# A change to a kernel

A Trainium2 kernel in raw Bass. Each change is traced through the code before it is run; then its result is given, and at the end why.

## The inputs

From the reference program:

~~~python
kernel_name = 'mk_flamingo_gated_d4_seqx_r8_8ae23c'
~~~

The reference program's inputs, by name, type and shape:

~~~text
x: float32 [128, 64, 128]
ctx_1024: float32 [128, 64, 128]
mask_BxS_ik0: int32 [128, 64]
mask_Bx1xSxS2_ik1: int32 [128, 1, 64, 64]
mask_BxS2_ik1: int32 [128, 64]
g_xattn: float32 [4]
g_ffn: float32 [4]
L0_xattn_igate_w: float32 [8, 384]
L0_xattn_igate_b: float32 [8]
L0_xattn_fgate_w: float32 [8, 384]
L0_xattn_fgate_b: float32 [8]
L0_xattn_norm_w: float32 [128]
L0_ffn_w1_w: float32 [512, 128]
L0_ffn_w1_s: float32 [512]
L0_ffn_w2_w: float32 [512, 128]
L0_ffn_w2_s: float32 [512]
L0_ffn_h1_w: float32 [512, 512]
L0_ffn_h1_s: float32 [512]
L0_ffn_h2_w: float32 [512, 512]
L0_ffn_h2_s: float32 [512]
L0_ffn_w3_w: float32 [128, 512]
L0_ffn_w3_s: float32 [128]
L1_xattn_wq: float32 [128, 128]
L1_xattn_bq: float32 [128]
L1_xattn_wk: float32 [128, 128]
L1_xattn_bk: float32 [128]
L1_xattn_wv: float32 [128, 128]
L1_xattn_bv: float32 [128]
L1_xattn_wo: float32 [128, 128]
L1_xattn_bo: float32 [128]
L1_ffn_w_gate: float32 [384, 128]
L1_ffn_w_up: float32 [384, 128]
L1_ffn_w_down: float32 [128, 384]
L2_xattn_W_out: float32 [128, 128]
L2_xattn_b_out: float32 [128]
L2_ffn_Wg: float32 [8, 128, 128]
L2_ffn_Wu: float32 [8, 128, 128]
L2_ffn_Wd: float32 [8, 128, 128]
L2_ffn_Wr: float32 [128, 8]
L2_ffn_temperature: float32 [1]
L3_xattn_Wq_w: float32 [128, 128]
L3_xattn_Wq_b: float32 [128]
L3_xattn_Wk_w: float32 [128, 128]
L3_xattn_Wk_b: float32 [128]
L3_ffn_wqkv: float32 [2, 128, 1536]
L3_ffn_q_scale: float32 [2, 64]
L3_ffn_k_scale: float32 [2, 64]
L3_ffn_wo: float32 [2, 512, 128]
L3_ffn_ln_g: float32 [2, 128]
L3_ffn_ln_b: float32 [2, 128]
L3_ffn_w1: float32 [2, 128, 682]
L3_ffn_b1: float32 [2, 682]
L3_ffn_w2: float32 [2, 341, 128]
L3_ffn_b2: float32 [2, 128]
~~~

## The kernel

This version passes the check below. Parts that the changes do not touch are left out, as marked.

~~~python
from contextlib import ExitStack
import numpy as np
import concourse.bass as bass
from concourse import mybir
F32 = mybir.dt.float32
BF16 = mybir.dt.bfloat16
I32 = mybir.dt.int32
I16 = mybir.dt.int16
U16 = mybir.dt.uint16
ALU = mybir.AluOpType
ACT = mybir.ActivationFunctionType
AX = mybir.AxisListType.X
P = 128
S = 64
NB = 128
NT = NB * S // P
PAIRS = NT // 2
CH = 512
NCH = NB * S // CH
CHUNK_PAIRS = NCH // 2
TPC = CH // P
NEG = -1e30
ROUND = 12582912.0
def past(n):
    return n + 1
class Stage:
# ... lines 27 to 35 left out
    def sb(self, name, shape, dt=F32):
        return self.stack.enter_context(self.nc.sbuf_tensor(f"{self.name}_{name}", list(shape), dt))
    def two(self, name, shape, dt=F32):
        return [self.sb(f"{name}{j}", shape, dt) for j in range(2)]
    def sem(self, name):
        self.sems.append(self.nc.alloc_semaphore(f"{self.name}_{name}"))
        return self.sems[-1]
    def counter(self, name, start=1):
        sem = self.sem(name)
        self.nc.sync.sem_inc(sem, start)
        return sem
    def sem2(self, name):
        return [self.counter(f"{name}{j}") for j in range(2)]
def at(it, j, lag, work, pairs=PAIRS):
    pair, j = it + (j + lag) // 2, (j + lag) % 2
# ... lines 51 to 53 left out
    for it in (-1, 0):
# ... lines 55 to 59 left out
    for it in (pairs - 1, pairs):
# ... lines 61 to 64 left out
def done(it, j, back=0):
# ... lines 66 to 69 left out
def at4(it, j, lag, work, quads=QUADS):
# ... lines 71 to 74 left out
    for it in (-1, 0):
# ... lines 76 to 80 left out
    for it in (quads - 1, quads):
        for j in range(4):
            step(it, j)
def setup(nc, m, d):
    LOADS = 4
    part = NT // LOADS
# ... lines 87 to 96 left out
            def _(sp):
                for n in range(LOADS):
                    tiles = slice(n * part, n * part + part)
                    sp.dma_start(m.X[:, tiles, :], d["x"][:, tiles, :]).then_inc(x_in[n], 16)
            @block.scalar
            def _(act):
                for tile, src in consts:
                    act.dma_start(tile[:], src).then_inc(loaded, 16)
                act.wait_ge(loaded, n_loads)
                act.activation(m.tanh_g[:], m.gates[:], ACT.Tanh)
                act.copy(m.ident_bf[:], m.ident[:])
                act.copy(m.causal_bf[:], m.causal[:])
                act.wait_ge(filled, 1)
            @block.vector
            def _(dve):
                dve.memset(m.ones_row[:], 1.0).then_inc(filled, 1)
                for n in range(LOADS):
                    dve.wait_ge(x_in[n], 16)
                    with dve.Fori(n * part // TPC, (n + 1) * part // TPC) as it:
                        for t in range(TPC):
                            dve.bn_stats(m.S6[:, it * TPC + t, :], m.X[:, it * TPC + t, :])
# ... lines 118 to 138 left out
            def _(act):
                act.wait_ge(step, 3)
                act.activation(delta[:], spread[:], ACT.Sqrt).then_inc(rooted, 1)
def normed(dve, m, dst, t, src=None):
    src = m.X if src is None else src
# ... lines 144 to 149 left out
def repeat_heads(ap, h):
    return ap[:, None, :].broadcast_to([ap.shape[0], h, ap.shape[1]])
def gated_memory(nc, m, d):
    H, W = 8, 16
    SUPERS = NCH // 4
    WIDE = 4 * P
    with Stage(nc, "gates") as st:
# ... lines 157 to 172 left out
        gate = [[m.A_all[:, (2 + n) * CH:(3 + n) * CH] for n in range(2)], [m.B[0][:, n * CH:n * CH + CH] for n in range(2)]]
# ... lines 174 to 179 left out
        with nc.Block() as block:
# ... lines 181 to 183 left out
                    sp.dma_start(tile[:], d[src]).then_inc(e["weights"], 16)
# ... lines 185 to 201 left out
            def _(pool):
                pool.memset(m.vd[:, :, :, W:W + 1], 1.0)
                for c in range(NCH):
                    tiles = slice(c * TPC, c * TPC + TPC)
                    pool.wait_ge(e["averaged"], c + 1)
                    pool.tensor_tensor(m.vd[:, tiles].rearrange("p t h w -> p (t h) w")[:, :, 0:W], by_head(rows[c % 2][:]),
                                       spread_heads(mean[c % 2][:], W), ALU.subtract).then_inc(e["centered"], 1)
                for half in range(2):
                    pool.wait_ge(m.mask_in, half * 32 + 32)
                    pool.tensor_scalar(m.masks[:, half * NT // 2:(half + 1) * NT // 2], m.mask_raw[:], 0, -1e20,
                                       ALU.is_equal, ALU.mult).then_inc(e["masked"], 1)
            @block.vector
            def _(dve):
# ... lines 215 to 252 left out
                dve.wait_ge(e["weights"], 64)
# ... lines 254 to 273 left out
                dve.tensor_tensor(by_row[:], bias[:].rearrange("p (n h) -> p n h", n=2),
                                  m.head_row[:, None, :].broadcast_to([P, 2, H]), ALU.mult).then_inc(e["bias_spread"], 1)
# ... lines 276 to 282 left out
                for n in range(NCH + 4):
# ... lines 284 to 287 left out
                    s, part = divmod(n - 4, 4)
# ... lines 289 to 294 left out
                dve.wait_ge(e["scaled"], 16)
# ... lines 296 to 299 left out
            def _(act):
# ... lines 301 to 316 left out
                for n in range(NCH + 4):
                    if n < NCH:
                        copy_x(n)
                    s, part = divmod(n - 4, 4)
# ... lines 321 to 325 left out
            def _(pe):
                def turn(c):
# ... lines 328 to 350 left out
                for n in range(NCH + 4):
                    if n < NCH:
                        turn(n)
                    s, part = divmod(n - 4, 4)
# ... lines 355 to 358 left out
    with Stage(nc, "memory") as st:
# ... lines 360 to 362 left out
        ctx_in, v_in = ([st.sem(f"{n}{j}") for j in range(4)] for n in ("ctx_in", "v_in"))
# ... lines 364 to 367 left out
        ssq, sums = st.sb("ssq", [P, NT, H]), st.sb("sums", [P, NT, H])
        den, root, error = (st.sb(n, [P, 4 * H]) for n in ("den", "root", "error"))
        seen, ready = st.sem("seen"), st.sem("ready")
        (spread, scored, exped, weighed, mixed, kept, reduced) = (
            st.counter(n, BEFORE) for n in ("spread", "scored", "exped", "weighed", "mixed", "kept", "reduced"))
# ... lines 373 to 391 left out
        with nc.Block() as block:
            @block.sync
            def _(sp):
                def load_ctx(it, j):
                    sp.wait_ge(scored, done(it, j, 4))
                    sp.dma_start(ctxT[j][:], d["ctxT"][it * 4 + j]).then_inc(ctx_in[j], 16)
                    sp.wait_ge(mixed, done(it, j, 4))
                    sp.dma_start(vd[j][:], m.vd[:, it * 4 + j]).then_inc(v_in[j], 16)
                def step(it, j):
                    at4(it, j, 4, load_ctx)
                steps_m(sp, step)
            @block.gpsimd
            def _(pool):
# ... lines 405 to 418 left out
                def apply(it, j):
# ... lines 420 to 423 left out
                    pool.tensor_tensor(heads, heads, spread_heads(root[:], W), ALU.mult).then_inc(scaled, 1)
                    pool.wait_ge(scaled, past(it + 1))
                    pool.sem_inc(seen, 1)
                    pool.tensor_tensor(u, u, repeat_heads(m.norm_w[:], 4), ALU.mult).then_inc(weighted, 1)
# ... lines 428 to 435 left out
            def _(dve):
                def weigh(it, j):
                    dve.wait_ge(scored, done(it, j))
                    dve.wait_ge(exped, done(it, j))
                    dve.wait_ge(mixed, done(it, j, 2))
# ... lines 441 to 468 left out
                def add(it, j):
                    xs = quad(m.X, it)
                    dve.wait_ge(weighted, past(it + 1))
                    dve.tensor_tensor(xs, xs, quad(m.xnT, it), ALU.add).then_inc(added, 1)
                def measure(it, j):
                    dve.wait_ge(added, past(it + 1))
                    for t in range(4):
                        dve.bn_stats(m.S6[:, it * 4 + t, :], m.X[:, it * 4 + t, :])
                dve.memset(cover[:], 0.0).then_inc(ready, 1)
                dve.tensor_copy(eye_bf[:], m.eye64[:])
                dve.wait_ge(ready, 1)
                for b in range(2):
                    r = slice(b * S, b * S + S)
                    last = dve.tensor_copy(cover[r, r], m.causal[r, :])
                last.then_inc(ready, 1)
# ... lines 484 to 496 left out
            def _(act):
# ... lines 498 to 501 left out
                def keep(it, j):
                    t = it * 4 + j
                    act.wait_ge(mixed, done(it, j))
                    act.wait_ge(reduced, done(it, j, 2))
                    act.activation(sq[j % 2][:], out[j % 2][:, :, 0:W], ACT.Square)
                    act.copy(sums[:, t, :], out[j % 2][:, :, W])
                    act.copy(m.xnT[:, t, :].rearrange("p (h w) -> p h w", h=H), out[j % 2][:, :, 0:W]).then_inc(kept, 1)
                def pick(it, j):
                    act.wait_ge(z_made, past(it))
                    act.copy(line_k[:], m.lines_k[:, bass.ds(it * P, P)]).then_inc(picked, 1)
                def invert(it, j):
                    act.wait_ge(capped, past(it + 1))
                    act.wait_ge(scaled, past(it))
                    act.activation(root[:], den[:], ACT.Ln).then_inc(logged, 1)
                    act.wait_ge(logged, past(it + 1))
                    act.activation(root[:], root[:], ACT.Exp, scale=-0.5).then_inc(rooted, 1)
# ... lines 518 to 527 left out
            def _(pe):
                def lines(it, j):
                    pe.wait_ge(exped, done(it, 3, 4))
                    for g in range(4):
                        pe.matmul(z[g], cover[:], repeat_heads(eye_bf[:], H), start=True, stop=False)
# ... lines 533 to 535 left out
                    for g in range(4):
                        r = slice(g * 32, g * 32 + 32)
                        for b in range(2):
                            c = slice(b * S, b * S + S)
# ... lines 540 to 542 left out
                def scores(it, j):
# ... lines 544 to 547 left out
                    for r in range(2):
                        for b in range(2):
                            rr, c = slice(r * S, r * S + S), slice(b * S, b * S + S)
# ... lines 551 to 553 left out
                def mix(it, j):
# ... lines 555 to 558 left out
                    for h in range(H):
                        for b in range(2):
                            r = slice(b * S, b * S + S)
                            last = pe.matmul(out[j % 2][r, h], cT[j % 2][r, h], vd[j][r, h],
                                             start=True, stop=True)
                    last.then_inc(mixed, 1)
                pe.wait_ge(ready, 2)
# ... lines 566 to 571 left out
def normed_chunk(dve, m, dst, first):
    for t in range(TPC):
        last = normed(dve, m, dst[:, t], first + t)
    return last
def feature_major(nc, m, name, dst, router=None, prefetch=()):
    with Stage(nc, name) as st:
        xn = st.two("xn", [P, TPC, P])
        xnT = st.two("xnT", [P, TPC, P]) if router else None
        normed_x, turned, copied, placed = (st.sem2(n) for n in ("normed_x", "turned", "copied", "placed"))
        routed, kept = st.sem2("routed"), st.sem2("kept")
        bank = [m.A[j][:, 0:CH].rearrange("p (t k) -> p t k", t=TPC) for j in range(2)]
        logits = [m.B[j][:, 0:TPC * 8].rearrange("p (t e) -> p t e", t=TPC) for j in range(2)]
        prefetched = st.sem("prefetched")
        with nc.Block() as block:
            @block.sync
            def _(sp):
                for tile, src in prefetch:
                    sp.dma_start(tile, src).then_inc(prefetched, 16)
                if prefetch:
                    sp.wait_ge(prefetched, 16 * len(prefetch))
            @block.vector
            def _(dve):
# ... lines 594 to 596 left out
                def keep(it, j):
                    dve.wait_ge(routed[j], past(it + 1))
                    dve.tensor_copy(router[1][:, bass.ds(it * 8 + 4 * j, TPC), :], logits[j]).then_inc(kept[j], 1)
# ... lines 600 to 605 left out
            def _(pe):
                def turn(it, j):
                    pe.wait_ge(normed_x[j], past(it + 1))
                    pe.wait_ge(copied[j], past(it))
                    for t in range(TPC):
                        last = pe.transpose(bank[j][:, t], xn[j][:, t], m.ident[:])
                    last.then_inc(turned[j], 1)
                def route(it, j):
                    pe.wait_ge(copied[j], past(it + 1))
                    pe.wait_ge(kept[j], past(it))
                    for t in range(TPC):
                        last = pe.matmul(logits[j][:, t], xnT[j][:, t], router[0][:], start=True, stop=True)
                    last.then_inc(routed[j], 1)
                def step(it, j):
                    at(it, j, 0, turn, CHUNK_PAIRS)
                    if router:
                        at(it, j, -1, route, CHUNK_PAIRS)
                steps(pe, step, CHUNK_PAIRS)
            @block.scalar
            def _(act):
                def copy_x(it, j):
                    act.wait_ge(turned[j], past(it + 1))
                    if router:
                        act.wait_ge(placed[j], past(it))
                        act.wait_ge(routed[j], past(it))
                        act.copy(xnT[j][:], bank[j]).then_inc(copied[j], 1)
                    else:
                        act.copy(dst[:, bass.ds(it * 8 + 4 * j, TPC), :], bank[j]).then_inc(copied[j], 1)
                def step(it, j):
                    at(it, j, 0, copy_x, CHUNK_PAIRS)
                steps(act, step, CHUNK_PAIRS)
            @block.gpsimd
            def _(pool):
                if router:
                    with pool.Fori(0, CHUNK_PAIRS) as it:
                        for j in range(2):
                            pool.wait_ge(copied[j], past(it + 1))
                            pool.tensor_copy(dst[:, bass.ds(it * 8 + 4 * j, TPC), :], xnT[j][:]).then_inc(placed[j], 1)
def add_tiles(dve, m, added, count, it, first, y):
    xs = m.X[:, bass.ds(first, TPC), :]
    dve.tensor_tensor(xs, xs, y, ALU.add).then_inc(added, 1)
    dve.wait_ge(added, past(count))
    for k in range(TPC):
# ... lines 649 to 655 stand in the diff
    h1, h2, w3 = sb("h1", [P, F, F * P]), sb("h2", [P, F, F * P]), sb("w3", [P, F, P])
    s = sb("s", [P, 4, F])
    s3 = sb("s3", [P, P])
    srcs = [(w1, "l0f_w1"), (w2, "l0f_w2"), (h1, "l0f_h1"), (h2, "l0f_h2"), (w3, "l0f_w3"), (s, "l0f_s"),
# ... lines 660 to 733 stand in the diff
    xnT = own.enter_context(nc.sbuf_tensor("l2f_xnT", [P, NT, P], F32))
    wr = own.enter_context(nc.sbuf_tensor("l2f_wr", [P, E], F32))
    mix = own.enter_context(nc.sbuf_tensor("l2f_mix", [P, NT, E], F32))
    temp = own.enter_context(nc.sbuf_tensor("l2f_temp", [P, 1], F32))
    lower_e = own.enter_context(nc.sbuf_tensor("l2f_lower_e", [P, E, E], F32))
    with Stage(nc, "l2f_in") as st:
        loaded = st.sem("loaded")
        with nc.Block() as block:
            @block.sync
            def _(sp):
                for tile, src in ((wr, "l2f_wr"), (temp, "l2f_temp"), (lower_e, "c_lower_e")):
                    sp.dma_start(tile[:], d[src]).then_inc(loaded, 16)
                sp.wait_ge(loaded, 48)
    wg, wu, wd = (own.enter_context(nc.sbuf_tensor(f"l2f_{n}", [P, E, P], F32)) for n in ("wg", "wu", "wd"))
    feature_major(nc, m, "l2f_turn", xnT, router=(wr, mix),
                  prefetch=[(wg[:], d["l2f_wg"]), (wu[:], d["l2f_wu"]), (wd[:], d["l2f_wd"])])
    with Stage(nc, "route") as st:
        inh, w, fb, mask, dist = (st.sb(n, [P, NT, E]) for n in ("inh", "w", "fb", "mask", "dist"))
        above, equal = st.sb("above", [P, NT, E, E]), st.sb("equal", [P, NT, E, E])
        total, none, some = st.sb("total", [P, NT]), st.sb("none", [P, NT]), st.sb("some", [P, NT])
        flat = lambda x: x[:].rearrange("p t e -> p (t e)")
        step, exped = st.sem("step"), st.sem("exped")
        with nc.Block() as block:
            @block.vector
            def _(dve):
                count = [0]
                def then(ins):
                    count[0] += 1
                    ins.then_inc(step, 1)
                    dve.wait_ge(step, count[0])
                then(dve.reciprocal(temp[:], temp[:]))
                then(dve.tensor_scalar(flat(mix), flat(mix), temp[:], None, ALU.mult))
                dve.wait_ge(exped, 1)
                then(dve.tensor_scalar(flat(inh), flat(inh), 1.0, None, ALU.add))
                then(dve.reciprocal(flat(inh), flat(inh)))
                then(dve.tensor_scalar(flat(mask), flat(inh), LOWER, None, ALU.is_ge))
                then(dve.scalar_tensor_tensor(flat(mask), flat(inh), UPPER, flat(mask), ALU.is_le, ALU.mult))
                then(dve.tensor_scalar(flat(inh), flat(inh), CENTER, None, ALU.subtract))
                then(dve.scalar_tensor_tensor(flat(dist), flat(inh), -1.0, flat(inh), ALU.mult, ALU.max))
# ... lines 773 to 798 left out
            def _(act):
                act.wait_ge(step, 2)
                act.activation(inh[:], mix[:], ACT.Exp, scale=-1.0).then_inc(exped, 1)
                act.wait_ge(step, 8)
                act.activation(w[:], dist[:], ACT.Exp, scale=-10.0).then_inc(exped, 1)
                act.activation(fb[:], dist[:], ACT.Exp, scale=-1.0 / 0.3).then_inc(exped, 1)
    with Stage(nc, "l2f") as st:
        gate, hid = st.two("gate", [P, 2, CH]), st.two("hid", [P, 2, CH])
        up, silued, hidden, down = (st.sem2(n) for n in ("up", "silued", "hidden", "down"))
        added = [st.counter(f"added{j}", TPC + 1) for j in range(2)]
        def used(experts):
            return (experts + 1) * TPC + 1
        bank = lambda j, e, n: (m.A, m.B)[e % 2][j][:, n * CH:n * CH + CH]
        with nc.Block() as block:
# ... lines 813 to 824 left out
            def _(pe):
                def expand(it, e, j):
                    x = xnT[:, bass.ds(it * 8 + 4 * j, TPC), :]
                    pe.wait_ge(added[j], used(it * E + e - 1))
                    pe.matmul(bank(j, e, 0), wg[:, e], x, start=True, stop=True)
                    pe.matmul(bank(j, e, 1), wu[:, e], x, start=True, stop=True).then_inc(up[j], 1)
                def contract(it, e, j):
                    pe.wait_ge(hidden[j], past(it * E + e + 1))
                    for t in range(TPC):
                        last = pe.matmul(bank(j, e, 0)[:, t * P:t * P + P],
                                         hid[j][:, e % 2, t * P:t * P + P], wd[:, e],
                                         start=True, stop=True)
                    last.then_inc(down[j], 1)
                def step(it, e):
                    if exists(it):
                        expand(it, e, 0)
                    if exists(before(it, e)[0]):
                        contract(*before(it, e), 1)
                    if exists(it):
                        expand(it, e, 1)
                        contract(it, e, 0)
                each_expert(pe, step)
            @block.scalar
            def _(act):
                with act.Fori(0, CHUNK_PAIRS) as it:
                    for e in range(E):
                        for j in range(2):
                            act.wait_ge(up[j], past(it * E + e + 1))
                            act.activation(gate[j][:, e % 2], bank(j, e, 0), ACT.Silu).then_inc(silued[j], 1)
            @block.vector
            def _(dve):
                def multiply(it, e, j):
                    dve.wait_ge(silued[j], past(it * E + e + 1))
                    dve.tensor_tensor(hid[j][:, e % 2], bank(j, e, 1), gate[j][:, e % 2], ALU.mult)\
                       .then_inc(hidden[j], 1)
                def add(it, e, j):
                    dve.wait_ge(down[j], past(it * E + e + 1))
                    dve.wait_ge(added[j], used(it * E + e))
                    for t in range(TPC):
                        tile = it * 8 + 4 * j + t
                        dve.scalar_tensor_tensor(m.X[:, tile, :], bank(j, e, 0)[:, t * P:t * P + P],
                                                 mix[:, tile, e:e + 1], m.X[:, tile, :],
                                                 ALU.mult, ALU.add).then_inc(added[j], 1)
                def measure(it, j):
                    dve.wait_ge(added[j], used(it * E + E))
# ... lines 870 to 872 left out
                def step(it, e):
                    if exists(it):
                        multiply(it, e, 0)
# ... lines 876 to 879 left out
                    if exists(it):
                        multiply(it, e, 1)
# ... lines 882 to 885 left out
def attention16(nc, m, d, name, projected, gate_at):
    H, W = 16, 8
    E, R = 4, 4
    G = H // 2
    NW = 2 * (W + 1)
    with Stage(nc, name) as st:
# ... lines 892 to 894 left out
        if projected:
# ... lines 896 to 899 left out
            scale = st.sb("scale", [P, NT])
# ... lines 901 to 904 left out
            xnT, kT = st.two("xnT", [P, P]), st.two("kT", [P, P])
        else:
            ctx2 = [st.sb(f"ctx2{j}", [P, 2, P]) for j in range(4)]
        xn, ctxT = st.two("xn", [P, P]), [st.sb(f"ctxT{j}", [P, P]) for j in range(4)]
        qT, kx = st.two("qT", [P, P]), st.two("kx", [P, 2, E, S])
        vd = [st.sb(f"vd{j}", [P, 2, G, 2, W + 1]) for j in range(4)]
        prob, pT = st.two("prob", [P, H, S]), st.two("pT", [P, G, P])
        top, inv = st.two("top", [P, R, E]), st.two("inv", [P, H])
        o, oT = st.two("o", [P, P]), st.two("oT", [P, P])
        loaded, masked, ones_set, biased, seen = (st.sem(n) for n in ("loaded", "masked", "ones_set", "biased", "seen"))
        ctx_in, ctx2_in = ([st.sem(f"{n}{j}") for j in range(4)] for n in ("ctx_in", "ctx2_in"))
        (normed_x, moved, turned, v_made, copied, q_made, k_set, q_set, spread, values, scored, max_done, shifted, exped, p_turned,
         p_copied, mixed, inverted, o_done, o_turned, o_copied, out_done, updated, added) = (
            st.counter(n, BEFORE) for n in (
                "normed_x", "moved", "turned", "v_made", "copied", "q_made", "k_set", "q_set", "spread", "values", "scored", "max_done",
                "shifted", "exped", "p_turned", "p_copied", "mixed", "inverted", "o_done", "o_turned", "o_copied",
                "out_done", "updated", "added"))
# ... lines 922 to 925 left out
        out = mixes[:, 0:G * NW].rearrange("p (h w) -> p h w", h=H)
# ... lines 927 to 932 left out
        with nc.Block() as block:
            @block.sync
            def _(sp):
                for tile, src in loads:
                    sp.dma_start(tile, src).then_inc(loaded, 16)
# ... lines 938 to 950 left out
            def _(pool):
                for j in range(4):
                    for b in range(2):
                        pool.tensor_copy(vd[j][:, b, :, :, W], repeat_heads(m.half[:], G)).then_inc(ones_set, 1)
# ... lines 955 to 964 left out
                def apart(it, j):
                    pool.wait_ge(ctx2_in[j], it * 32 + 32)
                    pool.wait_ge(mixed, done(it, j, 4))
# ... lines 968 to 985 left out
            def _(dve):
# ... lines 987 to 997 left out
                def outputs(it, j):
                    dve.wait_ge(mixed, done(it, j))
# ... lines 1000 to 1004 left out
                def update(it, j):
# ... lines 1006 to 1010 left out
                    dve.scalar_tensor_tensor(m.X[:, t, :], y_out, m.tanh_g[:, gate_at:gate_at + 1], m.X[:, t, :],
                                             ALU.mult, ALU.add).then_inc(added, 1)
                def measure(it, j):
                    t = it * 4 + j
                    dve.wait_ge(added, done(it, j))
# ... lines 1016 to 1043 left out
            def _(act):
                def copy_o(it, j):
# ... lines 1046 to 1049 left out
                    act.copy(oT[j % 2][:], turned_o).then_inc(o_copied, 1)
                def copy_p(it, j):
                    act.wait_ge(p_turned, done(it, j))
                    act.wait_ge(mixed, done(it, j, 2))
                    act.copy(pT[j % 2][:].rearrange("p g q -> p (g q)"), turned_p[:]).then_inc(p_copied, 1)
                def copy_x(it, j):
                    act.wait_ge(v_made, done(it, j))
                    act.wait_ge(q_made, done(it, j, 2))
                    act.copy(xnT[j % 2][:], x_in).then_inc(copied, 1)
# ... lines 1059 to 1061 left out
                def keep_v(it, j):
                    act.wait_ge(v_made, done(it, j))
                    act.wait_ge(mixed, done(it, j, 4))
# ... lines 1065 to 1068 left out
                def exps(it, j):
                    by = scale[:, bass.ds(it * 4 + j, 1)] if projected else float(P) ** -0.5
                    act.wait_ge(shifted, done(it, j))
                    act.activation(prob[j % 2][:], prob[j % 2][:], ACT.Exp, scale=by).then_inc(exped, 1)
                def set_q(it, j):
# ... lines 1074 to 1078 left out
                    else:
                        act.copy(qT[j % 2][:], x_in).then_inc(q_set, 1)
# ... lines 1081 to 1097 left out
            def _(pe):
# ... lines 1099 to 1112 left out
                def turn_o(it, j):
                    pe.wait_ge(o_done, done(it, j))
                    if not projected:
                        pe.wait_ge(added, done(it, j, 1))
# ... lines 1117 to 1125 left out
                def turn_x(it, j):
                    pe.wait_ge(normed_x, done(it, j))
                    pe.wait_ge(q_set, done(it, j, 1))
                    pe.wait_ge(added, done(it, j, 6) if not isinstance(it, int) else max(done(it, j, 6), BEFORE))
# ... lines 1130 to 1139 left out
                def project_q(it, j):
                    pe.wait_ge(copied, done(it, j))
                    pe.wait_ge(values, done(it, j))
                    pe.matmul(x_in, wq[:], xnT[j % 2][:], start=True, stop=True).then_inc(q_made, 1)
# ... lines 1144 to 1184 left out
def l3_xattn(nc, m, d, own):
    CQ = NCH // 4
    W = P + 1
    with Stage(nc, "l3x") as st:
# ... lines 1189 to 1192 left out
        xn, xnT, qT, kT = (st.two(n, [P, TPC, P]) for n in ("xn", "xnT", "qT", "kT"))
# ... lines 1194 to 1210 left out
        first = lambda it, j: it * 16 + TPC * j
# ... lines 1212 to 1230 left out
            def _(pool):
                pool.wait_ge(mask_in, 16)
                for c in range(NCH):
                    tiles = slice(c * TPC, c * TPC + TPC)
                    pool.tensor_scalar(factor[:, tiles], raw[:, tiles], float(P) ** -0.5, None, ALU.mult)
                    pool.tensor_scalar(extra[:, tiles], raw[:, tiles], 0, -1e9, ALU.is_equal, ALU.mult)\
                        .then_inc(factored, 1)
# ... lines 1238 to 1359 left out
def l1_ffn(nc, m, d, own):
    F, BLOCK, KINDS = 3, 32, 2
# ... lines 1362 to 1365 left out
    sb = lambda n, s, dt=F32: own.enter_context(nc.sbuf_tensor("l1f_" + n, s, dt))
# ... lines 1367 to 1398 left out
    with Stage(nc, "l1f") as st:
        loaded_w, started, step, ready = (st.sem(n) for n in ("loaded_w", "started", "step", "ready"))
# ... lines 1401 to 1406 left out
        made, seen = [st.counter(f"made{n}") for n in range(3)], [st.counter(f"seen{n}") for n in range(3)]
# ... lines 1408 to 1416 left out
        producted, rounded_o, unrounded_o, down, added = (
            st.sem2(n) for n in ("producted", "rounded_o", "unrounded_o", "down", "added"))
        with nc.Block() as block:
# ... lines 1420 to 1436 left out
            def _(dve):
                count = [0]
                def then(ins):
                    count[0] += 1
                    ins.then_inc(step, 1)
                    dve.wait_ge(step, count[0])
# ... lines 1443 to 1555 left out
                def multiply(it, j):
                    dve.wait_ge(rounded_o[j], past(it))
                    c = it * 2 + j
                    dve.tensor_tensor(prod[j], chunk_of(gateq, c), chunk_of(upq, c), ALU.mult)\
                       .then_inc(producted[j], 1)
# ... lines 1561 to 1575 left out
            def _(pool):
                blocks = lambda x: x.rearrange("p (n k) -> p n k", k=BLOCK)
                pool.wait_ge(w_scaled, 1)
                pool.tensor_tensor(blocks(q), blocks(w), spread_heads(inv, BLOCK), ALU.mult).then_inc(w_clipped, 1)
                pool.wait_ge(w_clipped, 1)
                pool.tensor_scalar(q, q, 7.0, -8.0, ALU.min, ALU.max).then_inc(w_clipped, 1)
                pool.wait_ge(w_rounded, 2)
                pool.tensor_tensor(blocks(q), blocks(q), spread_heads(big, BLOCK), ALU.mult).then_inc(w_made, 1)
# ... lines 1584 to 1647 left out
            def _(pe):
# ... lines 1649 to 1663 left out
                up = lambda o, dst, x: pe.matmul(dst, wT[:, o], x, start=True, stop=True)
                gate = lambda o, dst, x: pe.matmul(dst, wT[:, F + o], x, start=True, stop=True)
                def turn(it, j):
# ... lines 1667 to 1671 left out
                def expand(it, j):
# ... lines 1673 to 1709 left out
                def contract(it, j):
                    pe.wait_ge(unrounded_o[j], past(it + 1))
                    pe.wait_ge(added[j], past(it))
                    for t in range(TPC):
                        for o in range(F):
                            last = pe.matmul(m.A[j][:, t * P:t * P + P], oq[j][:, o * CH + t * P:o * CH + t * P + P],
                                             wT[:, 2 * F + o], start=(o == 0), stop=(o == F - 1))
                    last.then_inc(down[j], 1)
# ... lines 1718 to 1721 left out
INNER = HEADS3 * W3
HID3 = int(P * 4 * 2 / 3)
PARTS3 = [(n, min(P, HID3 - n)) for n in range(0, HID3, P)]
def local_attention(nc, m, d, y, layer):
    G = HEADS3 // 2
    with Stage(nc, f"la{layer}") as st:
# ... lines 1728 to 1730 left out
        by, by_swapped = st.sb("by", [P, 2, W3]), st.sb("by_swapped", [P, 2, W3])
# ... lines 1732 to 1735 left out
        sq, scaled, turned, sines = (st.two(n, [P, 2, INNER]) for n in ("sq", "scaled", "turned", "sines"))
# ... lines 1737 to 1743 left out
        loaded, ready, ones_set, tiles_free, lengths_seen = (
# ... lines 1745 to 1756 left out
        made, keyed, tried, used = m.A[0], m.A[1], m.B[0], m.B[1]
        banks = lambda x: x[:].rearrange("p (u c) -> p u c", u=2)
# ... lines 1759 to 1767 left out
        with nc.Block() as block:
# ... lines 1769 to 1886 left out
            def _(pool):
# ... lines 1888 to 1898 left out
                def scale(it, j):
# ... lines 1900 to 2006 left out
def gated_gelu(nc, m, d, y, layer):
    with Stage(nc, f"gg{layer}") as st:
        F = len(PARTS3)
        w1, w2 = st.sb("w1", [P, 2 * HID3]), st.sb("w2", [P, F, P])
# ... lines 2011 to 2021 left out
        gate, hid = st.two("gate", [P, F, CH]), st.two("hid", [P, F, CH])
        loaded, ready, zeroed, ones_set = (st.sem(n) for n in ("loaded", "ready", "zeroed", "ones_set"))
        h_in = [st.sem(f"h_in{j}") for j in range(2)]
        (stat, parts, terms, aggregated, rooted, normed_h, turned, copied, up, gelued, hidden, down, added) = (
            st.sem2(n) for n in ("stat", "parts", "terms", "aggregated", "rooted", "normed_h", "turned",
                                 "copied", "up", "gelued", "hidden", "down", "added"))
# ... lines 2028 to 2031 left out
        with nc.Block() as block:
            @block.sync
            def _(sp):
                for tile, src in loads:
                    sp.dma_start(tile, src).then_inc(loaded, 16)
                sp.wait_ge(zeroed, 2)
                with sp.Fori(0, CHUNK_PAIRS) as it:
                    for j in range(2):
                        ty = y[:, bass.ds(it * 8 + 4 * j, TPC), :]
                        sp.wait_ge(normed_h[j], past(it))
                        sp.dma_start(hs[j][:, :, 0:S], ty[:, :, 0:S]).then_inc(h_in[j], 16)
                        for b in range(0, P, S):
                            sp.dma_start(hs[j][b + 1:b + S, :, S:P], ty[b:b + S - 1, :, S:P]).then_inc(h_in[j], 16)
            @block.vector
            def _(dve):
# ... lines 2047 to 2070 left out
                def products(it, j, some):
# ... lines 2072 to 2096 left out
            def _(pool):
                pool.memset(half_power[:], -0.5).then_inc(ready, 1)
                pool.wait_ge(ready, 1)
                with pool.Fori(0, CHUNK_PAIRS) as it:
                    for j in range(2):
                        pool.wait_ge(aggregated[j], past(it + 1))
                        pool.wait_ge(normed_h[j], past(it))
                        pool.tensor_tensor(rstd[j][:], var[j][:], half_power[:], ALU.pow).then_inc(rooted[j], 1)
# ... lines 2105 to 2121 left out
            def _(pe):
                def turn(it, j):
# ... lines 2124 to 2127 left out
                def expand(it, j):
                    pe.wait_ge(copied[j], past(it + 1))
                    pe.wait_ge(added[j], past(it))
                    for o, (n, k) in enumerate(PARTS3):
                        if o >= 2:
                            pe.wait_ge(hidden[j], past(it * F + o - 1))
                        pe.matmul(up_bank(j, o)[0:k], w1[:, n:n + k], hT[j][:], start=True, stop=True)
                        pe.matmul(gate_bank(j, o)[0:k], w1[:, HID3 + n:HID3 + n + k], hT[j][:],
                                  start=True, stop=True).then_inc(up[j], 1)
                def contract(it, j):
                    pe.wait_ge(hidden[j], past(it * F + F))
                    for t in range(TPC):
                        dst = A1[j][:, t * P:t * P + P]
                        for o, (_, k) in enumerate(PARTS3):
                            k += (o == F - 1)
                            last = pe.matmul(dst, hid[j][0:k, o, t * P:t * P + P], w2[0:k, o],
                                             start=(o == 0), stop=(o == F - 1))
                    last.then_inc(down[j], 1)
# ... lines 2146 to 2156 left out
            def _(dve):
                with dve.Fori(0, NCH // 2) as it:
                    for t in range(2 * TPC):
                        normed(dve, m, y[:, it * 2 * TPC + t, :], it * 2 * TPC + t)
# ... lines 2161 to 2166 left out
            def _(dve):
                with dve.Fori(0, NCH) as it:
                    for xs, ys in ((m.X[:, bass.ds(it * TPC, TPC), :], y[:, bass.ds(it * TPC, TPC), :]),):
                        dve.scalar_tensor_tensor(xs, ys, m.tanh_g[:, 7:8], xs, ALU.mult, ALU.add)
class Memory:
    def __init__(self, nc, ctx):
        def sb(name, shape, dt=F32):
            return ctx.enter_context(nc.sbuf_tensor(name, list(shape), dt))
# ... lines 2175 to 2189 left out
        self.A_all = ctx.enter_context(nc.psum_tensor("A", [P, 2048], F32))
        self.A = [self.A_all[:, j * 1024:(j + 1) * 1024] for j in range(2)]
        self.B = [ctx.enter_context(nc.psum_tensor(f"B{j}", [P, 1024], F32)) for j in range(2)]
# ... lines 2193 to 2197 left out
            def _(sp):
                sp.dma_start(d["out"], m.X[:]).then_inc(stored, 16)
                sp.wait_ge(stored, 16)
# ... lines 2201 to 2211 left out
    sb = lambda n, s: own.enter_context(nc.sbuf_tensor(n, s, F32))
    m.xnT, m.vd = sb("xnT", [P, NT, P]), sb("vd", [P, NT, 8, 17])
# ... lines 2214 to 2234 left out
def rotary_tables():
# ... lines 2236 to 2241 left out
    scale = base[None, :] ** power[:, None]
    scale = np.concatenate([scale, scale], axis=-1)
    cos, sin = np.cos(freqs), np.sin(freqs)
    sin[:, :W3 // 2] *= f(-1.0)
    both = lambda t: np.ascontiguousarray(np.tile(np.stack([t * scale, t / scale], axis=1), (2, 1, 1)).astype(f))
# ... lines 2247 to 2322 left out
~~~

## The check

Each version is built for the chip and then run in the instruction-level simulator with its race detector on. The run must end, and the outputs must be finite and agree with the reference within bounds. A version can fail by a data race, a semaphore race, a deadlock, NaN or inf, wrong values, a read of memory that it has not written, or a refusal by the build. The simulator fills memory that was never written with NaN and refuses most reads of bytes that still belong to an earlier tile. The race detector takes semaphore waits and drains, with what follows from them, as order. Queue order serves between TensorE's matmuls and transposes, except in the row-tile case below; on another engine it does not order a compute instruction's write after an earlier compute instruction's read, whatever the distance. It also counts as data races, when nothing orders them, two engines on one PSUM bank and 32-partition quadrant, reads included; two matmuls from different row tiles of one tiling mode into one bank and quadrant; and two Pool instructions in which different Q7 cores both read or both write the same 16 partitions, the cores being counted from each operand's start partition. A wait on an engine's compute instruction covers its earlier compute instructions. Most reads of SBUF or PSUM bytes last written under another tensor's name are refused, padding included.

## Change 1, to the kernel above

~~~diff
--- before.py
+++ after.py
@@ -649,7 +649,7 @@
         last = dve.bn_stats(m.S6[:, first + k, :], m.X[:, first + k, :])
     return last
 def l0_ffn(nc, m, d, own):
-    F = 4
+    F, H = 4, CH // 2
     xnT = own.enter_context(nc.sbuf_tensor("l0f_xnT", [P, NT, P], F32))
     sb = lambda n, shape: own.enter_context(nc.sbuf_tensor(f"l0f_{n}", shape, F32))
     w1, w2 = sb("w1", [P, F * P]), sb("w2", [P, F * P])
@@ -660,74 +660,189 @@
             (s3, "l0f_s3")]
     feature_major(nc, m, "l0f_turn", xnT, prefetch=[(tile[:], d[src]) for tile, src in srcs])
     with Stage(nc, "l0f") as st:
-        gate, hid, mid, y = (st.two(n, [P, F, CH]) for n in ("gate", "hid", "mid", "y"))
-        scaled = st.sem("scaled")
-        up, silued, hidden, sum1, act1, sum2, act2 = (
-            st.sem2(n) for n in ("up", "silued", "hidden", "sum1", "act1", "sum2", "act2"))
-        down, scaled_y, added = st.sem2("down"), st.sem2("scaled_y"), st.sem2("added")
+        gate, hid, mid = (st.two(n, [P, F, CH]) for n in ("gate", "hid", "mid"))
+        y = st.two("y", [P, CH])
+        p1, u2, u4, u3 = (st.two(n, [P, 2, H]) for n in ("p1", "u2", "u4", "u3"))
+        mixed = [[st.sb(f"mixed{j}{n}", [P, 2, H]) for n in range(4)] for j in range(2)]
+        sums = [[st.sb(f"sums{n}{k}", [P, 2, 2 * P]) for k in range(5)] for n in range(2)]
+        z = gate
+        scaled, combined = st.sem("scaled"), st.sem("combined")
+        up, silued, hidden, down, scaled_y, added = (
+            st.sem2(n) for n in ("up", "silued", "hidden", "down", "scaled_y", "added"))
+        p1_kept, acted = st.sem2("p1_kept"), st.sem2("acted")
+        mixed_made = [st.sem2(f"t{n}_made") for n in (1, 3, 2, 4)]
+        products = [st.sem2(f"p{n}_ready") for n in (1, 6, 5, 7, 2, 3, 4)]
+        quarters = [st.sem2(f"{n}_made") for n in ("u2", "u4", "u3", "c22", "c11", "c12", "c21")]
         banks = [m.A[0][:, 0:CH], m.A[0][:, CH:2 * CH], m.B[0][:, 0:CH], m.B[0][:, CH:2 * CH]], \
                 [m.A[1][:, 0:CH], m.A[1][:, CH:2 * CH], m.B[1][:, 0:CH], m.B[1][:, CH:2 * CH]]
+        ALPHA, BETA, GAMMA, DELTA = range(4)
+        T1, T3, T2, T4 = range(4)
+        S1, S3, S2, S4, MINUS = range(5)
+        P1, P6, P5, P7, P2, P3, P4 = range(7)
+        U2, U4, U3, C22, C11, C12, C21 = range(7)
+        weight = lambda w, i, k: w[:, 2 * k:2 * k + 2, 2 * P * i:2 * P * i + 2 * P]
+        part = lambda x, k, t: x[:, 2 * k:2 * k + 2, H * t:H * t + H]
+        pair = lambda bank: bank.rearrange("p (o t) -> p o t", o=2)
         with nc.Block() as block:
+            @block.gpsimd
+            def _(pool):
+                count = [0]
+                def then(ins):
+                    count[0] += 1
+                    ins.then_inc(combined, 1)
+                    pool.wait_ge(combined, count[0])
+                for n, w in ((0, h1), (1, h2)):
+                    own_sums = sums[n]
+                    then(pool.tensor_tensor(own_sums[S1][:], weight(w, 1, 0), weight(w, 1, 1), ALU.add))
+                    then(pool.tensor_tensor(own_sums[S2][:], own_sums[S1][:], weight(w, 0, 0), ALU.subtract))
+                    then(pool.tensor_tensor(own_sums[S3][:], weight(w, 0, 0), weight(w, 1, 0), ALU.subtract))
+                    then(pool.tensor_tensor(own_sums[S4][:], weight(w, 0, 1), own_sums[S2][:], ALU.subtract))
+                    then(pool.tensor_scalar(own_sums[MINUS][:], weight(w, 1, 1), -1.0, None, ALU.mult))
             @block.tensor
             def _(pe):
+                def multiply(j, n, bank, weights, x):
+                    for o in range(2):
+                        for k in range(2):
+                            last = pe.matmul(bank[:, o * H:o * H + H], weights[:, k, o * P:o * P + P], x[:, k],
+                                             start=(k == 0), stop=(k == 1))
+                    last.then_inc(products[n][j], 1)
+                def expand(it, j):
+                    x = xnT[:, bass.ds(it * 8 + 4 * j, TPC), :]
+                    for o in range(F):
+                        if o == 0:
+                            pe.wait_ge(scaled_y[j], past(it))
+                        if o >= 2:
+                            pe.wait_ge(hidden[j], past(it * 4 + o - 1))
+                        c = slice(o * P, o * P + P)
+                        pe.matmul(banks[j][2 * (o % 2)], w1[:, c], x, start=True, stop=True)
+                        pe.matmul(banks[j][2 * (o % 2) + 1], w2[:, c], x, start=True, stop=True).then_inc(up[j], 1)
+                def middle(it, j, n, w, src):
+                    turn, bank, t, own_sums = it * 2 + n, banks[j], mixed[j], sums[n]
+                    if n == 0:
+                        pe.wait_ge(hidden[j], past(it * 4 + 4))
+                    else:
+                        pe.wait_ge(acted[j], past(it * 2 + 1))
+                    multiply(j, P1, bank[ALPHA], weight(w, 0, 0), part(src, 0, 0))
+                    pe.wait_ge(combined, 5 * n + 5)
+                    pe.wait_ge(mixed_made[T4][j], past(turn + 1))
+                    multiply(j, P6, bank[BETA], own_sums[S2], t[T2])
+                    multiply(j, P5, bank[GAMMA], own_sums[S1], t[T1])
+                    multiply(j, P7, bank[DELTA], own_sums[S3], t[T3])
+                    pe.wait_ge(p1_kept[j], past(turn + 1))
+                    multiply(j, P2, bank[ALPHA], weight(w, 0, 1), part(src, 1, 0))
+                    pe.wait_ge(quarters[U2][j], past(turn + 1))
+                    multiply(j, P3, bank[BETA], own_sums[S4], part(src, 1, 1))
+                    pe.wait_ge(quarters[U3][j], past(turn + 1))
+                    multiply(j, P4, bank[DELTA], own_sums[MINUS], t[T4])
+                def contract(it, j):
+                    pe.wait_ge(acted[j], past(it * 2 + 2))
+                    for t in range(TPC):
+                        for k in range(F):
+                            last = pe.matmul(banks[j][0][:, t * P:t * P + P], hid[j][:, k, t * P:t * P + P],
+                                             w3[:, k], start=(k == 0), stop=(k == F - 1))
+                    last.then_inc(down[j], 1)
                 with pe.Fori(0, NCH // 2) as it:
                     for j in range(2):
-                        x = xnT[:, bass.ds(it * 8 + 4 * j, TPC), :]
-                        for o in range(F):
-                            if o == 0:
-                                pe.wait_ge(scaled_y[j], past(it))
-                            if o >= 2:
-                                pe.wait_ge(hidden[j], past(it * 4 + o - 1))
-                            c = slice(o * P, o * P + P)
-                            pe.matmul(banks[j][2 * (o % 2)], w1[:, c], x, start=True, stop=True)
-                            pe.matmul(banks[j][2 * (o % 2) + 1], w2[:, c], x, start=True, stop=True)\
-                              .then_inc(up[j], 1)
-                    for weights, src, ready, done in ((h1, hid, hidden, sum1), (h2, mid, act1, sum2)):
+                        expand(it, j)
+                    for n, w, src in ((0, h1, hid), (1, h2, mid)):
                         for j in range(2):
-                            pe.wait_ge(ready[j], past(it * 4 + 4))
-                            for o in range(F):
-                                for k in range(F):
-                                    last = pe.matmul(banks[j][o], weights[:, k, o * P:o * P + P], src[j][:, k],
-                                                     start=(k == 0), stop=(k == F - 1))
-                                last.then_inc(done[j], 1)
+                            middle(it, j, n, w, src[j])
                     for j in range(2):
-                        pe.wait_ge(act2[j], past(it * 4 + 4))
-                        for t in range(TPC):
-                            for k in range(F):
-                                last = pe.matmul(banks[j][0][:, t * P:t * P + P], hid[j][:, k, t * P:t * P + P],
-                                                 w3[:, k], start=(k == 0), stop=(k == F - 1))
-                        last.then_inc(down[j], 1)
+                        contract(it, j)
             @block.scalar
             def _(act):
+                def middle(it, j, n, dst):
+                    turn = it * 2 + n
+                    act.wait_ge(products[P1][j], past(turn + 1))
+                    act.wait_ge(quarters[C11][j], past(turn))
+                    act.copy(p1[j][:], pair(banks[j][ALPHA])).then_inc(p1_kept[j], 1)
+                    for o in range(F):
+                        if o % 2 == 0:
+                            act.wait_ge(quarters[C21 if o else C12][j], past(turn + 1))
+                        last = act.activation(dst[j][:, o], z[j][:, o], ACT.Gelu, scale=s[:, n + 2, o:o + 1])
+                    last.then_inc(acted[j], 1)
                 with act.Fori(0, NCH // 2) as it:
                     for j in range(2):
                         for o in range(F):
                             act.wait_ge(up[j], past(it * 4 + o + 1))
                             act.activation(gate[j][:, o], banks[j][2 * (o % 2)], ACT.Silu, scale=s[:, 0, o:o + 1])\
                                .then_inc(silued[j], 1)
-                    for n, ready, dst, done in ((2, sum1, mid, act1), (3, sum2, hid, act2)):
+                    for n, dst in ((0, mid), (1, hid)):
                         for j in range(2):
-                            for o in range(F):
-                                act.wait_ge(ready[j], past(it * 4 + o + 1))
-                                act.activation(dst[j][:, o], banks[j][o], ACT.Gelu, scale=s[:, n, o:o + 1])\
-                                   .then_inc(done[j], 1)
+                            middle(it, j, n, dst)
             @block.vector
             def _(dve):
+                def hide(it, j, o):
+                    dve.wait_ge(silued[j], past(it * 4 + o + 1))
+                    dve.scalar_tensor_tensor(hid[j][:, o], banks[j][2 * (o % 2) + 1], s[:, 1, o:o + 1],
+                                             gate[j][:, o], ALU.mult, ALU.mult).then_inc(hidden[j], 1)
+                def combine(it, j, n, which):
+                    turn, t, src = it * 2 + n, mixed[j], (hid, mid)[n][j]
+                    if which == T1:
+                        if n == 0:
+                            dve.wait_ge(hidden[j], past(it * 4 + 4))
+                        else:
+                            dve.wait_ge(acted[j], past(it * 2 + 1))
+                        made = dve.tensor_tensor(t[T1][:], part(src, 0, 1), part(src, 0, 0), ALU.subtract)
+                    elif which == T3:
+                        made = dve.tensor_tensor(t[T3][:], part(src, 1, 1), part(src, 0, 1), ALU.subtract)
+                    elif which == T2:
+                        dve.wait_ge(mixed_made[T1][j], past(turn + 1))
+                        made = dve.tensor_tensor(t[T2][:], part(src, 1, 1), t[T1][:], ALU.subtract)
+                    else:
+                        dve.wait_ge(mixed_made[T2][j], past(turn + 1))
+                        made = dve.tensor_tensor(t[T4][:], t[T2][:], part(src, 1, 0), ALU.subtract)
+                    made.then_inc(mixed_made[which][j], 1)
+                def add_quarter(it, j, n, which):
+                    turn, bank = it * 2 + n, banks[j]
+                    if which == U2:
+                        dve.wait_ge(products[P6][j], past(turn + 1))
+                        dve.wait_ge(p1_kept[j], past(turn + 1))
+                        made = dve.tensor_tensor(u2[j][:], pair(bank[BETA]), p1[j][:], ALU.add)
+                    elif which == U4:
+                        dve.wait_ge(products[P5][j], past(turn + 1))
+                        dve.wait_ge(quarters[U2][j], past(turn + 1))
+                        made = dve.tensor_tensor(u4[j][:], pair(bank[GAMMA]), u2[j][:], ALU.add)
+                    elif which == U3:
+                        dve.wait_ge(products[P7][j], past(turn + 1))
+                        made = dve.tensor_tensor(u3[j][:], pair(bank[DELTA]), u2[j][:], ALU.add)
+                    elif which == C22:
+                        dve.wait_ge(quarters[U3][j], past(turn + 1))
+                        made = dve.tensor_tensor(part(z[j], 1, 1), pair(bank[GAMMA]), u3[j][:], ALU.add)
+                    elif which == C11:
+                        dve.wait_ge(products[P2][j], past(turn + 1))
+                        made = dve.tensor_tensor(part(z[j], 0, 0), pair(bank[ALPHA]), p1[j][:], ALU.add)
+                    elif which == C12:
+                        dve.wait_ge(products[P3][j], past(turn + 1))
+                        made = dve.tensor_tensor(part(z[j], 0, 1), pair(bank[BETA]), u4[j][:], ALU.add)
+                    else:
+                        dve.wait_ge(products[P4][j], past(turn + 1))
+                        made = dve.tensor_tensor(part(z[j], 1, 0), pair(bank[DELTA]), u3[j][:], ALU.add)
+                    made.then_inc(quarters[which][j], 1)
+                def finish(it, j):
+                    dve.wait_ge(down[j], past(it + 1))
+                    out = banks[j][0].rearrange("p (t w) -> p t w", t=TPC)
+                    to_add = y[j][:].rearrange("p (t w) -> p t w", t=TPC)
+                    dve.tensor_tensor(to_add, out, repeat_heads(s3[:], TPC), ALU.mult).then_inc(scaled_y[j], 1)
+                    dve.wait_ge(scaled_y[j], past(it + 1))
+                    add_tiles(dve, m, added[j], it + 1, it, it * 8 + 4 * j, to_add)
                 dve.tensor_scalar(s3[:], s3[:], m.tanh_g[:, 4:5], None, ALU.mult).then_inc(scaled, 1)
                 dve.wait_ge(scaled, 1)
                 with dve.Fori(0, NCH // 2) as it:
+                    for o in range(F):
+                        hide(it, 0, o)
+                    for o in range(F):
+                        hide(it, 1, o)
+                        combine(it, 0, 0, o)
+                    for j, n, next_j, next_n in ((0, 0, 1, 0), (1, 0, 0, 1), (0, 1, 1, 1), (1, 1, None, None)):
+                        for which in (U2, U4, U3, C22):
+                            add_quarter(it, j, n, which)
+                            if next_j is not None:
+                                combine(it, next_j, next_n, which)
+                        for which in (C11, C12, C21):
+                            add_quarter(it, j, n, which)
                     for j in range(2):
-                        for o in range(F):
-                            dve.wait_ge(silued[j], past(it * 4 + o + 1))
-                            dve.scalar_tensor_tensor(hid[j][:, o], banks[j][2 * (o % 2) + 1], s[:, 1, o:o + 1],
-                                                     gate[j][:, o], ALU.mult, ALU.mult).then_inc(hidden[j], 1)
-                    for j in range(2):
-                        dve.wait_ge(down[j], past(it + 1))
-                        out = banks[j][0].rearrange("p (t w) -> p t w", t=TPC)
-                        z = y[j][:, 0].rearrange("p (t w) -> p t w", t=TPC)
-                        dve.tensor_tensor(z, out, repeat_heads(s3[:], TPC), ALU.mult).then_inc(scaled_y[j], 1)
-                        dve.wait_ge(scaled_y[j], past(it + 1))
-                        add_tiles(dve, m, added[j], it + 1, it, it * 8 + 4 * j, z)
+                        finish(it, j)
 def l2_ffn(nc, m, d, own):
     E = 8
     LOWER, UPPER, CENTER = 0.5 - float(np.log(4.0 / 3.0)), 0.5, 1.0 / float(np.e)
~~~

### Trace

1. The diff, in order.
- `H = 256`. `y` shrinks to two [P, 512]. `p1, u2, u4, u3`, eight `mixed` and ten `sums` are new [P, 2, 256] tensors. `z = gate`.
- Semaphores: new `combined`, `p1_kept`, `acted`, `mixed_made`, `products`, `quarters`. `sum1, act1, sum2, act2` go.
- Pool: forms `sums` from `h1` and `h2`.
- PE: `expand` and `contract` keep their form. `middle` makes seven half-size products in ALPHA..DELTA of `banks[j]`.
- ACT: copies P1 to `p1`, then runs Gelu from `z`.
- DVE: `hide`, `combine`, `add_quarter`, `finish` and a new interleave.

2. Algebra. With A_ik = `weight(w, i, k)` and B_kt = `part(x, k, t)`, the code has S1=A21+A22, S2=S1-A11, S3=A11-A21, S4=A12-S2. It has T1=B12-B11, T3=B22-B12, T2=B22-T1, T4=T2-B21. U2=P1+P6, U4=U2+P5, U3=U2+P7. C22=P5+U3, C11=P2+P1. C12=P3+U4 with P3=S4·B22. C21=P4+U3 with P4=(-A22)·T4. Expanding C12: P1+P6+P5 + (A12-S2)B22 = A11B11+S2(T2-B22)+S1T1+A12B22. T2-B22=-T1 and S1-S2=A11, so it becomes A11B11+A11T1+A12B22 = A11B12+A12B22. C21 = A11B11+S2T2+S3T3-A22T4 reduces by the same identities to A21B11+A22B21. The constants agree with list orders: `t` names (1,3,2,4) match T1,T3,T2,T4, and `products` (1,6,5,7,2,3,4) match P1..P4. Gelu scales stay `s[:, 2]` and `s[:, 3]` through `n + 2`.

3. Shapes and legality. `weights[:, k, o*P:o*P+P]` is [128,128] and `x[:, k]` is [128,256], so the output is 256 fp32 columns, half a 2 KiB bank. Does the second `o` group's start flag damage the first? The skill's PSUM page says it clears bits, not data, over the bank. Group o=0 has already stopped, so nothing of it accumulates later. Each DVE add has one PSUM input; Pool touches SBUF only. Every operand starts at partition 0.

4. Space. Old stage: 4×16 = 64 KiB. New: gate, hid, mid 48, y 4, p1/u2/u4/u3 16, mixed 16, sums 20, giving 104 KiB. With X 32, xnT 32 and weights about 22.6 KiB, the visible sum is about 191 KiB, plus S6 1.5 and small constants. The Memory lines are left out, so the total cannot be formed; about 208 KiB is usable. Nothing printed exceeds it. Semaphores in the stage: 2+12+4+8+14+14 = 54.

5. Pool. `then` waits after each of ten increments, so S2's read of S1 and S4's read of S2 are ordered. PE waits `combined` for 5 at n=0 and 10 at n=1, and those counts mean exactly the first and second five instructions. The value stays up in later trips. `h1` and `h2` came in by prefetch with a wait in the preceding stage.

6. PE banks at it=0, j=0, n=0. Before P1 overwrites ALPHA, PE waits `hidden[0]` ≥ 5, all four hides. Each hide followed `silued`, so ACT's reads of ALPHA and GAMMA and DVE's of BETA and DELTA are over. P2 re-uses ALPHA after `p1_kept` ≥ 2; P3 re-uses BETA after U2 ≥ 2; P4 re-uses DELTA after U3 ≥ 2. GAMMA is read by U4 and C22 and is not rewritten in the turn. At n=1 PE waits `acted[0]` ≥ 2, and the last Gelus wait C21, a wait which covers C22, C11 and C12. Every bank has been read.

7. Are ACT and DVE ever on one bank? ACT reads ALPHA only for P1; DVE reads it only at C11, after P2, itself after `p1_kept`. During expand they read different banks. The collision does not occur.

8. `z = gate`: can C22 overwrite gate under its own engine's earlier hide? T1 at n=0 waits `hidden[j]` ≥ it*4+5 on DVE before any quarter of that j, so the reads finished. At n=1, `combine(it, 0, 1, T1)` runs within the (1,0) quarters and waits `acted[0]`; the Gelu reads of z are finished. `combine(it, 1, 1, T1)` likewise waits `acted[1]`. For ACT's Silu at it=1 over its own Gelu reads at it=0: acted 3 → contract → down → scaled_y → expand → up. Closed by a full chain.

9. p1, u and mixed. ACT's p1 rewrite waits C11 ≥ past(turn), which also covers U2's read; at turn 0 the counter starts at 1. U2 reads p1 after `p1_kept`. U4 waits U2. C22 waits U3, which covers U4 too, so C12's read of u4 is ordered although U4's semaphore is never waited. Rewriting u2 in turn 1 waits P6, which PE starts only after acted, hence after all quarters. T2 waits T1, T4 waits T2, and PE's T4 wait covers T3. T1's overwrite waits acted (n=1) or hidden (n=0 of the next trip), both beyond the last P4.

10. hid and mid. Gelu n=1 writes hid after C12 of turn 1. The n=0 readers of hid, P1 to P3 and combine, precede acted turn 0. mid is rewritten at it=1 after its n=1 readers, through contract. The next hide over hid follows scaled_y → expand → silued. ACT waits C12 for rows 0-1, which brings C11 as an earlier DVE instruction, and C21 for rows 2-3, which brings C22.

11. Deadlock. DVE hides j=0, then alternates hide(1,o) with combine(0,0,o). PE's `expand(1)` at o=2 needs hidden[1] ≥ 2, given by hide(1,0); the combine right after it needs only finished hides of j=0. For (0,0): P1; ACT copy; P6, P5, P7; U2; P2, P3; U4, U3; P4; C21; Gelu. In (1,0) DVE waits acted[0], which needs only C21(0,0), issued before. PE at (0,1) needs T4 of turn 1, made inside the (1,0) quarters, whose products PE issued earlier. A middle trip, it=3: turns 6 and 7, waits P ≥ 8 and 9, contract acted ≥ 9, hidden ≥ 17. Last trip it=7: turns 14 and 15, acted ends 17, contract waits past(16)=17. No cycle appears.

12. `finish` writes y after the previous add, which `add_tiles` waited on through `added`. Its x-add waits scaled_y.

13. Numerics. The sums are fp32 and a few operands deep; the rounding growth is small, though later rounding and thresholds could magnify it slightly. The riskiest access is C22's write into gate, closed by `dve.wait_ge(hidden[j], past(it * 4 + 4))` and `dve.wait_ge(acted[j], past(it * 2 + 1))`. The residual doubt is the SBUF total with unseen Memory tensors. The forecast is that the version passes.

Verdict before the run: it passes the check (chance of passing: 83 in 100).

### Result

The version passed the check. It also gave the right result on a Trainium2 chip.

## Why change 1 passed

A near version failed with a semaphore race:

~~~text
SemaphoreRace: DVE (I-3324) waits for semaphore $115 l0f_mixed_made0 >= 2, which can be met by SP (I-2878) (incremented it to 1), DVE (I-3311) (incremented it to 2) and also by DVE (I-3311) (incremented it to 2), DVE (I-3314) (incremented it to 3): on hardware the wait may pass after either.
~~~

From that version to this one (the hunks that bear on the fault; 5 others are left out):

~~~diff
--- before.py
+++ after.py
@@ -670,6 +670,8 @@
         up, silued, hidden, down, scaled_y, added = (
             st.sem2(n) for n in ("up", "silued", "hidden", "down", "scaled_y", "added"))
-        mixed_made, products, p1_kept, quarters, acted = (
-            st.sem2(n) for n in ("mixed_made", "products", "p1_kept", "quarters", "acted"))
+        p1_kept, acted = st.sem2("p1_kept"), st.sem2("acted")
+        mixed_made = [st.sem2(f"t{n}_made") for n in (1, 3, 2, 4)]
+        products = [st.sem2(f"p{n}_ready") for n in (1, 6, 5, 7, 2, 3, 4)]
+        quarters = [st.sem2(f"{n}_made") for n in ("u2", "u4", "u3", "c22", "c11", "c12", "c21")]
         banks = [m.A[0][:, 0:CH], m.A[0][:, CH:2 * CH], m.B[0][:, 0:CH], m.B[0][:, CH:2 * CH]], \
                 [m.A[1][:, 0:CH], m.A[1][:, CH:2 * CH], m.B[1][:, 0:CH], m.B[1][:, CH:2 * CH]]
@@ -725,16 +723,16 @@
                     else:
                         pe.wait_ge(acted[j], past(it * 2 + 1))
-                    multiply(j, bank[ALPHA], weight(w, 0, 0), part(src, 0, 0))
+                    multiply(j, P1, bank[ALPHA], weight(w, 0, 0), part(src, 0, 0))
                     pe.wait_ge(combined, 5 * n + 5)
-                    pe.wait_ge(mixed_made[j], past(turn * 4 + 4))
-                    multiply(j, bank[BETA], own_sums[S2], t[T2])
-                    multiply(j, bank[GAMMA], own_sums[S1], t[T1])
-                    multiply(j, bank[DELTA], own_sums[S3], t[T3])
+                    pe.wait_ge(mixed_made[T4][j], past(turn + 1))
+                    multiply(j, P6, bank[BETA], own_sums[S2], t[T2])
+                    multiply(j, P5, bank[GAMMA], own_sums[S1], t[T1])
+                    multiply(j, P7, bank[DELTA], own_sums[S3], t[T3])
                     pe.wait_ge(p1_kept[j], past(turn + 1))
-                    multiply(j, bank[ALPHA], weight(w, 0, 1), part(src, 1, 0), start=False)
-                    pe.wait_ge(quarters[j], quarter(turn, U4))
-                    multiply(j, bank[GAMMA], own_sums[S4], part(src, 1, 1), start=False)
-                    pe.wait_ge(quarters[j], quarter(turn, C22))
-                    multiply(j, bank[DELTA], own_sums[MINUS], t[T4], start=False)
+                    multiply(j, P2, bank[ALPHA], weight(w, 0, 1), part(src, 1, 0))
+                    pe.wait_ge(quarters[U2][j], past(turn + 1))
+                    multiply(j, P3, bank[BETA], own_sums[S4], part(src, 1, 1))
+                    pe.wait_ge(quarters[U3][j], past(turn + 1))
+                    multiply(j, P4, bank[DELTA], own_sums[MINUS], t[T4])
                 def contract(it, j):
                     pe.wait_ge(acted[j], past(it * 2 + 2))
@@ -798,31 +788,36 @@
                         made = dve.tensor_tensor(t[T3][:], part(src, 1, 1), part(src, 0, 1), ALU.subtract)
                     elif which == T2:
-                        dve.wait_ge(mixed_made[j], past(turn * 4 + 1))
+                        dve.wait_ge(mixed_made[T1][j], past(turn + 1))
                         made = dve.tensor_tensor(t[T2][:], part(src, 1, 1), t[T1][:], ALU.subtract)
                     else:
-                        dve.wait_ge(mixed_made[j], past(turn * 4 + 3))
+                        dve.wait_ge(mixed_made[T2][j], past(turn + 1))
                         made = dve.tensor_tensor(t[T4][:], t[T2][:], part(src, 1, 0), ALU.subtract)
-                    made.then_inc(mixed_made[j], 1)
+                    made.then_inc(mixed_made[which][j], 1)
                 def add_quarter(it, j, n, which):
                     turn, bank = it * 2 + n, banks[j]
                     if which == U2:
-                        dve.wait_ge(products[j], product(turn, P6))
+                        dve.wait_ge(products[P6][j], past(turn + 1))
                         dve.wait_ge(p1_kept[j], past(turn + 1))
                         made = dve.tensor_tensor(u2[j][:], pair(bank[BETA]), p1[j][:], ALU.add)
                     elif which == U4:
-                        dve.wait_ge(products[j], product(turn, P5))
-                        dve.wait_ge(quarters[j], quarter(turn, U2))
+                        dve.wait_ge(products[P5][j], past(turn + 1))
+                        dve.wait_ge(quarters[U2][j], past(turn + 1))
                         made = dve.tensor_tensor(u4[j][:], pair(bank[GAMMA]), u2[j][:], ALU.add)
+                    elif which == U3:
+                        dve.wait_ge(products[P7][j], past(turn + 1))
+                        made = dve.tensor_tensor(u3[j][:], pair(bank[DELTA]), u2[j][:], ALU.add)
                     elif which == C22:
-                        dve.wait_ge(products[j], product(turn, P7))
-                        dve.wait_ge(quarters[j], quarter(turn, U4))
-                        made = dve.tensor_tensor(part(z[j], 1, 1), pair(bank[DELTA]), u4[j][:], ALU.add)
+                        dve.wait_ge(quarters[U3][j], past(turn + 1))
+                        made = dve.tensor_tensor(part(z[j], 1, 1), pair(bank[GAMMA]), u3[j][:], ALU.add)
+                    elif which == C11:
+                        dve.wait_ge(products[P2][j], past(turn + 1))
+                        made = dve.tensor_tensor(part(z[j], 0, 0), pair(bank[ALPHA]), p1[j][:], ALU.add)
                     elif which == C12:
-                        dve.wait_ge(products[j], product(turn, P3))
-                        made = dve.tensor_tensor(part(z[j], 0, 1), pair(bank[GAMMA]), u2[j][:], ALU.add)
+                        dve.wait_ge(products[P3][j], past(turn + 1))
+                        made = dve.tensor_tensor(part(z[j], 0, 1), pair(bank[BETA]), u4[j][:], ALU.add)
                     else:
-                        dve.wait_ge(products[j], product(turn, P4))
-                        made = dve.tensor_tensor(part(z[j], 1, 0), pair(bank[DELTA]), u2[j][:], ALU.add)
-                    made.then_inc(quarters[j], 1)
+                        dve.wait_ge(products[P4][j], past(turn + 1))
+                        made = dve.tensor_tensor(part(z[j], 1, 0), pair(bank[DELTA]), u3[j][:], ALU.add)
+                    made.then_inc(quarters[which][j], 1)
                 def finish(it, j):
                     dve.wait_ge(down[j], past(it + 1))
~~~

The easiest place to break was the chain of operand sums on DVE. T2 reads T1's result while T3, which T2 does not need, is issued between them. In this version T1 has its own semaphore per bank set: `mixed_made = [st.sem2(f"t{n}_made") for n in (1, 3, 2, 4)]`, waited as `dve.wait_ge(mixed_made[T1][j], past(turn + 1))`. At turn 0 that is a wait for 2, which only SP's start and T1's increment together can meet. T1 of the next turn comes after that wait.

The near version counted all four sums on one semaphore and waited `past(turn * 4 + 1)`, also 2 at turn 0. The message gives SP's start to 1, I-3311 to 2 and I-3314 to 3. I-3311 and I-3314 are likely T1 and T3, and I-3324 likely T2's wait. The wait is a race because two different sets of increments can meet it: SP's start with I-3311, or, while SP's start has not landed, I-3311 with I-3314. That rule comes from the message.

The split of `products` and `quarters` gives the same form, one product's increments on each counter beside SP's start, but no run shows those shared counters failing. The data order holds too. PE's T4 wait covers T3, `p1_kept` precedes P2's overwrite of ALPHA, the U2 and U3 waits precede P3 and P4, and the `hidden` and `acted` waits precede writes into `z = gate`.

The trace in hindsight. Steps 6, 8 and 9 closed the bank, `gate` and scratch overwrites, and step 11 the waits across engines. The trace never asked which increments can meet T2's wait. Step 2 matched the semaphore names to the products and step 9 used "T2 waits T1, T4 waits T2" for data order alone, so the risk that the near run shows was passed by rather than closed.

Step 7 is false in "DVE reads it only at C11": `finish` also reads ALPHA through `banks[j][0]`, after `down`. Its "ACT reads ALPHA only for P1" leaves out Silu's reads at o = 0 and 2, but the step's next sentence, on expand, covers them; the conclusion of no collision stands.

Step 4 rested on left-out Memory lines, and the result settles that space doubt and step 13's rounding doubt.

To carry over. When same-engine instructions are chained by waits with an unneeded one issued between producer and consumer, check which increments can meet each intermediate wait. A separate semaphore per product, as here, leaves only SP's start and that product's own increments on it, and the product's next increment comes after the wait.
